# A change to a kernel

A Trainium2 kernel in raw Bass. Each change is traced through the code before it is run; then its result is given, and at the end why.

## The inputs

The reference program's inputs, by name, type and shape:

~~~text
x: float32 [1250, 768]
src: int32 [41250]
dst: int32 [41250]
edge_weight: float32 [41250]
L0_gnn_Wd: float32 [768, 24]
L0_gnn_bd: float32 [24]
L0_gnn_Wu: float32 [24, 768]
L0_gnn_bu: float32 [768]
L0_gnn_W1: float32 [768, 256]
L0_gnn_b1: float32 [256]
L0_gnn_W2: float32 [256, 768]
L0_gnn_b2: float32 [768]
L0_ffn_ln_w: float32 [768]
L0_ffn_w_router: float32 [768, 16]
L0_ffn_wi: float32 [16, 768, 384]
L0_ffn_wo: float32 [16, 384, 768]
L1_gnn_W1: float32 [768, 768]
L1_gnn_a_src1: float32 [8, 96]
L1_gnn_a_dst1: float32 [8, 96]
L1_gnn_b1: float32 [768]
L1_gnn_W2: float32 [768, 768]
L1_gnn_a_src2: float32 [1, 768]
L1_gnn_a_dst2: float32 [1, 768]
L1_gnn_b2: float32 [768]
L1_ffn_Wqk: float32 [768, 1536]
L1_ffn_bqk: float32 [1536]
L1_ffn_Wv: float32 [3, 768, 256]
L1_ffn_bv: float32 [3, 256]
L1_ffn_conv_w: float32 [256, 1, 3]
L1_ffn_conv_b: float32 [256]
L1_ffn_glob: float32 [4, 256]
L1_ffn_pos_bias: float32 [64, 64]
L1_ffn_Wg1: float32 [768, 32]
L1_ffn_bg1: float32 [32]
L1_ffn_Wg2: float32 [32, 3]
L1_ffn_bg2: float32 [3]
L1_ffn_Wp: float32 [768, 768]
L1_ffn_bp: float32 [768]
~~~

## The kernel

This version passes the check below. Parts that the changes do not touch are left out, as marked.

~~~python
import math
from contextlib import ExitStack
import concourse.bass as bass
from concourse import mybir
F32 = mybir.dt.float32
BF16 = mybir.dt.bfloat16
I16 = mybir.dt.int16
I32 = mybir.dt.int32
U16 = mybir.dt.uint16
ALU = mybir.AluOpType
ACT = mybir.ActivationFunctionType
AX = mybir.AxisListType
N, D = 1250, 768
NT, T = 125, 10
K = D // 128
EPC, NC_E, EROWS = 125, 330, 110
EG = NC_E // EROWS
WIN = 25
NWIN = N // WIN
# ... lines 20 to 31 left out
def norm_and_turn(nc, name, src, dst, out, stat, eps_col, ident, ps, lo=None, src_in=None, consts=None, beside=None, banks=range(BANKS), early=None, shift=None):
    with ExitStack() as c:
# ... lines 34 to 50 left out
        def _(dve):
# ... lines 52 to 68 left out
            def norm(i):
# ... lines 70 to 75 left out
                for t in [t for t in by_dve if t // (T // 2) == i]:
                    nc.vector.tensor_scalar(dst[:, t, :], src[:, t, :], stat[:, t, 0:1], stat[:, t, 2:3],
                                            ALU.subtract, ALU.mult).then_inc(normed, 1)
# ... lines 79 to 96 left out
            if lo is not None:
                for g in range(len(groups)):
                    dve.wait_ge(hi_out, g + 1)
                    tensor, bank = place(g, lo)
                    nc.vector.tensor_tensor(tensor, bank, place(g, out)[0].bitcast(F32), ALU.subtract).then_inc(lo_out, 1)
# ... lines 102 to 155 left out
R = 24
# ... lines 157 to 159 left out
    def sb(name, shape, dt=F32):
        words = -(-math.prod(shape[1:]) * (2 if dt in (BF16, I16) else 4) // 32) * 8
        if taken[0] + words > slot.shape[1]:
            return c.enter_context(nc.sbuf_tensor(prefix + name, shape, dt))
        flat = slot[:shape[0], taken[0]:taken[0] + words]
        taken[0] += words
        flat = (flat if dt == F32 else flat.bitcast(dt))[:, 0:math.prod(shape[1:])]
        names = "abcd"[:len(shape) - 1]
        return flat.rearrange(f"p ({' '.join(names)}) -> p {' '.join(names)}", **dict(zip(names, shape[1:]))) if len(names) > 1 else flat
    return sb
def graph_inputs(nc, c, room, slot):
    sb = carve(nc, c, slot, "")
    g = {"wd": sb("c_wd", [128, K, R]), "wu": sb("c_wu", [R, D]), "bd": sb("c_bd", [96, 1]), "bu": sb("c_bu", [128, K]),
         "RT": sb("c_RT", [R + 1, N]), "wuT": sb("c_wuT", [128, K, R + 1]), "wr": sb("c_wr", [R + 1, H_GCN]),
         "w1": room[:, 0:K * H_GCN].rearrange("p (k h) -> p k h", k=K),
         "w2": room[:, K * H_GCN:K * H_GCN + 2 * D].rearrange("p (k d) -> p k d", k=2),
         "b1": room[:NT, 4 * D:4 * D + H_GCN], "b2": room[:NT, 5 * D:6 * D], "spare": room[:, 6 * D:8 * D],
         "raw": sb("g_raw", [EROWS, 2, EG, EPC], I32),
         "row": sb("g_row", [EROWS, 3, EG, EPC])}
    g.update({n: new_sem(nc, c, n) for n in ("edges_in", "low_in", "low_done", "low_out", "w1_in", "w2_in", "wuT_done", "wuT_out", "wr_done", "wr_out")})
    return g
def load_edges(sp, ins, g):
    for i, n in enumerate(("src", "dst")):
        sp.dma_start(g["raw"][:, i, :, :], ins[n].rearrange("(j p e) -> p j e", p=EROWS, e=EPC)).then_inc(g["edges_in"], 16)
    sp.dma_start(g["row"][:, 2, :, :], ins["edge_weight"].rearrange("(j p e) -> p j e", p=EROWS, e=EPC)).then_inc(g["edges_in"], 16)
def load_graph_weights(sp, ins, g):
    sp.dma_start(g["wd"][:], ins["L0_gnn_Wd"].rearrange("(k p) r -> p k r", p=128)).then_inc(g["low_in"], 16)
    sp.dma_start(g["wu"][:], ins["L0_gnn_Wu"]).then_inc(g["low_in"], 16)
    for i in range(len(CHUNKS)):
        sp.dma_start(g["bd"][32 * i:32 * i + R, :], ins["L0_gnn_bd"].rearrange("(r a) -> r a", a=1), allow_slow_non_contiguous=True).then_inc(g["low_in"], 16)
    sp.dma_start(g["bu"][:], ins["L0_gnn_bu"].rearrange("(k p) -> p k", p=128), allow_slow_non_contiguous=True).then_inc(g["low_in"], 16)
    sp.dma_start(g["w1"], ins["L0_gnn_W1"].rearrange("(k p) h -> p k h", p=128)).then_inc(g["w1_in"], 16)
def load_graph_weights_2(sp, ins, g):
    sp.dma_start(g["w2"], ins["L0_gnn_W2"].rearrange("(k p) d -> p k d", p=128)).then_inc(g["w2_in"], 16)
# ... lines 194 to 200 stand in the diff
    tab = {"A": A, "edge": sb("edge", [EPC, 5, NC_E + GR]), "dstf": sb("dstf", [EROWS, EG, EPC]), "srcf": sb("srcf", [EROWS, EG, EPC]), "hi": sb("hi", [EROWS, 2, EG, EPC]),
           "dlim": sb("dlim", [EROWS, 2, EG]), "lo_iota": sb("lo_iota", [EPC, 128], I16), "key_iota": sb("key_iota", [EPC, T, WIN], I16),
           "win_start": sb("win_start", [EPC, NWIN]), "chunk_no": sb("chunk_no", [EROWS, EG]), "zero_b": sb("zero_b", [EPC, 512], BF16),
# ... lines 204 to 210 stand in the diff
def edge_constants(nc, tab, ones):
    nc.gpsimd.memset(ones[:], 1.0).then_inc(tab["iotas"], 1)
    nc.gpsimd.iota(tab["lo_iota"][:], [[1, 128]], base=0, channel_multiplier=0).then_inc(tab["iotas"], 1)
    nc.gpsimd.iota(tab["key_iota"][:], [[N, T], [1, WIN]], base=0, channel_multiplier=0).then_inc(tab["iotas"], 1)
    nc.gpsimd.iota(tab["win_start"][:], [[WIN, NWIN]], base=0, channel_multiplier=0,
                   allow_small_or_imprecise_dtypes=True).then_inc(tab["iotas"], 1)
    nc.gpsimd.iota(tab["chunk_no"][:], [[EROWS, EG]], base=0, channel_multiplier=1,
                   allow_small_or_imprecise_dtypes=True).then_inc(tab["iotas"], 1)
    nc.gpsimd.memset(tab["zero_b"][:], 0.0).then_inc(tab["iotas"], 1)
def edge_rows(nc, dve, low, tab):
    raw, row, srcf, dstf, hi, dlim = low["raw"], low["row"], tab["srcf"], tab["dstf"], tab["hi"], tab["dlim"]
    dve.wait_ge(low["edges_in"], 48)
    nc.vector.tensor_copy(srcf[:], raw[:, 0])
    nc.vector.tensor_copy(dstf[:], raw[:, 1]).then_inc(tab["split"], 1)
    dve.wait_ge(tab["split"], 1)
    nc.vector.tensor_scalar(hi[:, 0], srcf[:], float(NT), None, ALU.is_ge).then_inc(tab["split"], 1)
    for t in range(2, T):
        dve.wait_ge(tab["split"], t)
        nc.vector.scalar_tensor_tensor(hi[:, (t + 1) % 2], srcf[:], float(NT * t), hi[:, t % 2],
# ... lines 230 to 232 left out
    nc.vector.scalar_tensor_tensor(row[:, 0], tile, -float(NT), srcf[:], ALU.mult, ALU.add)
    nc.vector.tensor_reduce(dlim[:, 0], dstf[:], AX.X, ALU.min)
    nc.vector.tensor_reduce(dlim[:, 1], dstf[:], AX.X, ALU.max)
    nc.vector.scalar_tensor_tensor(row[:, 1], tile, float(N), dstf[:], ALU.mult, ALU.add).then_inc(tab["rows_ready"], 1)
def edge_columns(nc, pe, low, tab, ident, ps):
    pe.wait_ge(tab["rows_ready"], 1)
    pe.wait_ge(low["edges_in"], 48)
    for i in range(3):
        for j in range(EG):
            last = nc.tensor.transpose(ps[:EPC, i, j * EROWS:(j + 1) * EROWS], low["row"][:, i, j, :], ident[:EROWS, :EROWS])
    last.then_inc(tab["cols_ready"], 1)
def edge_limits(nc, dve, tab, ps):
    iotas, rows_ready, cols_ready, marks_ready, lim_T, lim_sb, lim_T2, lims = (
        tab[n] for n in ("iotas", "rows_ready", "cols_ready", "marks_ready", "lim_T", "lim_sb", "lim_T2", "lims"))
    dlim, win_start, chunk_no, edge, wrest, wb, meets, part, marks, mark, lim, lim1, lim_i = (
        tab[n] for n in ("dlim", "win_start", "chunk_no", "edge", "wrest", "wb", "meets", "part", "marks", "mark", "lim", "lim1", "lim_i"))
    n = [0]
    def link(ins_):
        n[0] += 1
        ins_.then_inc(tab["limits"], 1)
        dve.wait_ge(tab["limits"], n[0])
    dve.wait_ge(iotas, 6)
    dve.wait_ge(rows_ready, 1)
    for j in range(EG):
        nc.vector.tensor_scalar(part[:, j], win_start[:EROWS], float(WIN - 1), dlim[:, 0, j:j + 1],
                                ALU.add, ALU.is_ge)
    for j in range(EG):
        link(nc.vector.tensor_scalar(meets[:, j], win_start[:EROWS], dlim[:, 1, j:j + 1], None, ALU.is_le))
# ... lines 261 to 263 left out
    link(nc.vector.scalar_tensor_tensor(marks[:, 0], meets[:], float(NC_E), marks[:, 1], ALU.mult, ALU.subtract))
    link(nc.vector.tensor_tensor(marks[:, 1], marks[:, 1], meets[:], ALU.add))
    link(nc.vector.tensor_tensor(mark[:], marks[:, :, 0], marks[:, :, 1], ALU.max))
    nc.vector.tensor_tensor(mark[:], mark[:], marks[:, :, 2], ALU.max).then_inc(marks_ready, 1)
    dve.wait_ge(cols_ready, 1)
    nc.vector.memset(edge[:, :, NC_E:], -1.0)
    nc.vector.tensor_copy(edge[:, 0, 0:NC_E], ps[:EPC, 0, 0:NC_E])
    nc.vector.tensor_copy(edge[:, 4, 0:NC_E], ps[:EPC, 1, 0:NC_E])
    link(nc.vector.tensor_copy(wrest[:], ps[:EPC, 2, 0:NC_E]))
    link(nc.vector.tensor_copy(wb[:], wrest[:]))
    link(nc.vector.tensor_copy(edge[:, 1, 0:NC_E], wb[:]))
    link(nc.vector.tensor_tensor(wrest[:], wrest[:], edge[:, 1, 0:NC_E], ALU.subtract))
    link(nc.vector.tensor_copy(wb[:], wrest[:]))
    link(nc.vector.tensor_copy(edge[:, 2, 0:NC_E], wb[:]))
    link(nc.vector.tensor_tensor(edge[:, 3, 0:NC_E], wrest[:], edge[:, 2, 0:NC_E], ALU.subtract))
    dve.wait_ge(lim_T, 1)
    for i in range(2):
        nc.vector.tensor_reduce(lim[:, i:i + 1], ps[:NWIN, 3, i * 128:i * 128 + EROWS], AX.X, ALU.max).then_inc(lim_sb, 1)
    dve.wait_ge(lim_T2, 1)
    link(nc.vector.tensor_copy(lim1[:, 2:4].rearrange("p a w -> p (a w)"),
                               ps[0:1, 3, 256:256 + 2 * NWIN]))
# ... lines 285 to 292 stand in the diff
    for i in range(2):
        last = nc.tensor.transpose(ps[:NWIN, 3, i * 128:i * 128 + EROWS], tab["mark"][:, i], ident[:EROWS, :EROWS])
    last.then_inc(tab["lim_T"], 1)
    pe.wait_ge(tab["lim_sb"], 2)
    for i in range(2):
        last = nc.tensor.transpose(ps[0:1, 3, 256 + i * NWIN:256 + (i + 1) * NWIN], tab["lim"][:, i:i + 1], ident[:NWIN, :NWIN])
    last.then_inc(tab["lim_T2"], 1)
def low_rank_up_turned(nc, pe, low, ident, ps):
    pe.wait_ge(low["low_in"], 96)
    for k in range(K):
        last = nc.tensor.transpose(ps[:, 3, k * R:(k + 1) * R], low["wu"][:, k * 128:(k + 1) * 128], ident[:R, :R])
    last.then_inc(low["wuT_done"], 1)
def low_rank_up_multiplied(nc, pe, low, ps):
    pe.wait_ge(low["wuT_out"], 2)
    pe.wait_ge(low["w1_in"], 16)
    for k in range(K):
        last = nc.tensor.matmul(ps[:R + 1, 4, 0:H_GCN], low["wuT"][:, k, :], low["w1"][:, k, :],
                                start=(k == 0), stop=(k == K - 1))
    last.then_inc(low["wr_done"], 1)
def low_rank_up_copies(nc, act, low, ps):
    act.wait_ge(low["low_in"], 96)
    nc.scalar.activation(low["wuT"][:, :, R], low["bu"][:], ACT.Copy).then_inc(low["wuT_out"], 1)
    act.wait_ge(low["wuT_done"], 1)
    nc.scalar.activation(low["wuT"][:, :, 0:R], ps[:, 3, 0:K * R].rearrange("p (k r) -> p k r", k=K), ACT.Copy).then_inc(low["wuT_out"], 1)
def low_rank_product_copy(nc, act, low, ps):
    act.wait_ge(low["wr_done"], 1)
    nc.scalar.activation(low["wr"][:], ps[:R + 1, 4, 0:H_GCN], ACT.Copy).then_inc(low["wr_out"], 1)
def dense_graph(nc, low, tab, cst, XT, MT, CT, ps):
    with ExitStack() as c:
        def sb(name, shape, dt=F32):
            return c.enter_context(nc.sbuf_tensor("g_" + name, shape, dt))
# ... lines 324 to 330 stand in the diff
        A = tab["A"]
        G = low["spare"][:EPC, 0:GR * T * WIN // 2].bitcast(BF16).rearrange("p (r g n) -> p r g n", r=2, g=HALF_GR)
# ... lines 333 to 344 stand in the diff
            return r
        def count(eng, r):
            return eng.snap(r, min_val=0, max_val=NWIN * (NC_E // GR + 1))
        def bounds(eng, name):
            pair = [eng.alloc_register(name + n) for n in ("_first", "_end")]
            set_bounds(eng, pair, 0)
            return pair
        def set_bounds(eng, pair, w):
            for r, value in zip(pair, limits(eng, w)):
                eng.reg_mov(r, value)
        def each_window(eng, w, pair, begun, work):
            with eng.Fori(eng.snap(pair[0], min_val=0, max_val=NC_E - 1), eng.snap(pair[1], min_val=1, max_val=NC_E), GR) as ch:
                work(ch, count(eng, begun))
                eng.reg_add(begun, begun, 1)
            set_bounds(eng, pair, w + 1)
        def pairs(x):
            return x.rearrange("p g (m two) -> p g m two", two=2)
        def pair_for_all(x, m):
            return x.unsqueeze(2).broadcast_to([EPC, HALF_GR, m, 2])
        def for_each_chunk(x, m):
            return x.rearrange("p (m two) -> p m two", two=2).unsqueeze(1).broadcast_to([EPC, HALF_GR, m, 2])
        @block.gpsimd
        def _(pool):
# ... lines 368 to 384 stand in the diff
            dve.wait_ge(iotas, 6)
# ... lines 386 to 413 stand in the diff
                for g, (n0, nn) in enumerate(CHUNKS):
                    last = nc.tensor.matmul(ps[32 * g:32 * g + R, 5 + g, 0:nn], low["wd"][:, k, :], XT[:, k, n0:n0 + nn],
                                            start=(k == 0), stop=(k == K - 1))
                    if k == K - 1:
                        last.then_inc(low["low_done"], 1)
            pe.wait_ge(lims, 1)
            pe.wait_ge(iotas, 6)
            pe.sem_inc(used, 2)
            begun = counter(pe, "begun_pe")
            pair = bounds(pe, "bounds_pe")
            def windows(bank):
                sums = ps[:, bank, :]
                def accumulate(ch, at):
                    for h in range(2):
                        pe.wait_ge(hot_dve, at * 2 + (h + 3))
                        pe.wait_ge(hot_act, at * 2 + (h + 2))
                        for g in range(HALF_GR):
                            for i in range(4):
                                off = 256 * (i == 3)
                                last = nc.tensor.matmul(sums[:, off:off + T * WIN], A[:, h, i, g, :], G[:, h, g, :],
# ... lines 434 to 436 left out
            with pe.Fori(0, NWIN // 2) as w2:
                for half in range(2):
                    w = w2 * 2 + half
                    pe.wait_ge(win_out, w + 1)
                    nc.tensor.matmul(ps[:, 5 + half, 0:2], zero_b[:, 0:128], zero_b[:, 0:2], start=True, stop=True).then_inc(win_done, 1)
                    each_window(pe, w, pair, begun, windows(5 + half))
            nc.tensor.matmul(ps[:, 7, 0:2], zero_b[:, 0:128], zero_b[:, 0:2], start=True, stop=True).then_inc(win_done, 1)
        @block.scalar
        def _(act):
# ... lines 446 to 450 left out
            act.sem_inc(win_out, 2)
            act.wait_ge(lims, 1)
            act.sem_inc(hot_act, 1)
            begun = counter(act, "begun_act")
            pair = bounds(act, "bounds_act")
            def last_part(ch, at):
                act.wait_ge(hot_act, at * 2 + 1)
                nc.scalar.activation(act_edges[:], edge[:, 3, bass.ds(ch, GR)], ACT.Copy).then_inc(copied_act, 1)
                act.wait_ge(copied_act, at + 1)
                for h in range(2):
                    act.wait_ge(hot_one, at * 2 + (h + 1))
                    for g in range(HALF_GR):
                        n = h * HALF_GR + g
                        last = nc.scalar.activation(A[:, h, 2, g, :], A[:, h, 3, g, :], ACT.Copy, scale=act_edges[:, n:n + 1])
                    last.then_inc(hot_act, 1)
            def last_parts(w):
                each_window(act, w, pair, begun, last_part)
            def copy_out(w, bank):
                act.wait_ge(win_done, w + 2)
                for i, dense in enumerate((MT, CT)):
                    last = nc.scalar.activation(dense[:, :, bass.ds(w * WIN, WIN)],
                                                ps[:NT, bank, 256 * i:256 * i + T * WIN].rearrange("p (a w) -> p a w", a=T), ACT.Copy)
                last.then_inc(win_out, 1)
            last_parts(0)
            with act.Fori(0, NWIN // 2 - 1) as w2:
# ... lines 476 to 478 left out
            last_parts(NWIN - 1)
            copy_out(NWIN - 2, 5)
            copy_out(NWIN - 1, 6)
def gcn(nc, ins, low, XT, MT, X, W, stat, ones, ps, g, early, XN, eps_col, moe, ring):
    H = H_GCN
    with ExitStack() as c:
        def sb(name, shape, dt=F32):
            return c.enter_context(nc.sbuf_tensor("c_" + name, shape, dt))
        def sem(name):
            return new_sem(nc, c, "c_" + name)
# ... lines 489 to 501 left out
        S = store[:NT, 0:N]
        part_deg = sem("part_deg")
        self_loop, deg_done, std_done, dinv_done = (
            sem("self_loop"), sem("deg_done"), sem("std_done"), sem("dinv_done"))
        hw_done, hw_out, agg_done, agg_out, tmp_done = (
            sem("hw_done"), sem("hw_out"), sem("agg_done"), sem("agg_out"), sem("tmp_done"))
        aggT_done, aggT_out, y_done, y_out, bias_done = (
            sem("aggT_done"), sem("aggT_out"), sem("y_done"), sem("y_out"), sem("bias_done"))
        fold_in = [sem(f"fold_in{i}") for i in range(FR)]
        a_in, multiplied, folded = sem("a_in"), sem("multiplied"), sem("folded")
        mean_done, root_done, rstd_done, shift_done, normed, turned, t_out = (
            sem("mean_done"), sem("root_done"), sem("rstd_done"), sem("shift_done"), sem("normed"), sem("turned"), sem("t_out"))
# ... lines 514 to 516 left out
        def _(sp):
            load_pair(sp, ins, ring, 0)
            sp.wait_ge(hw_done, T)
            for layer in range(2):
                if layer:
                    sp.wait_ge(folded, K)
                for i, key in enumerate(("a_src", "a_dst")):
                    sp.dma_start(g["a"][:, i, :], ins[f"L1_gnn_{key}{layer + 1}"].rearrange("h c -> (h c)").partition_broadcast(128)).then_inc(a_in, 16)
# ... lines 525 to 637 left out
        def _(dve):
# ... lines 639 to 659 left out
            for k in range(K):
# ... lines 661 to 664 left out
                nc.vector.tensor_tensor(prod[:], fold_w[:, k % FR, :].unsqueeze(1).broadcast_to([128, 2, D]), g["a"], ALU.mult).then_inc(multiplied, 1)
# ... lines 666 to 681 left out
            nc.vector.tensor_tensor(moe["wrl"][:], moe["wr"][:], moe["lnwc"][:].unsqueeze(2).broadcast_to([128, K, E_MOE]), ALU.mult).then_inc(moe["wrl_done"], 1)
# ... lines 683 to 713 left out
def wait_for_pair(eng, ring, kind, q):
    j = STREAM.index((kind, q))
    eng.wait_ge(ring["in"][j % SLOTS], 32 * (j // SLOTS + 1))
def route(nc, ins, W, X, XN, XT, stat, eps6, moe, ps, normd, ring, g):
    with ExitStack() as c:
        def sb(name, shape, dt=F32):
            return c.enter_context(nc.sbuf_tensor("r_" + name, shape, dt))
        def sem(name):
            return new_sem(nc, c, "r_" + name)
# ... lines 723 to 736 left out
        made, v, stored = sem("made"), sem("v"), sem("stored")
        msq_done, rms_done, ms_done, scaled, added, logits_done = (
            sem("msq_done"), sem("rms_done"), sem("ms_done"), sem("scaled"), sem("added"), sem("logits_done"))
        lgT_done, lgT_out, lg_done, exp_in, exp_out, oh_done, cum_done, inv_in, inv_done = (
            sem("lgT_done"), sem("lgT_out"), sem("lg_done"), sem("exp_in"),
            sem("exp_out"), sem("oh_done"), sem("cum_done"), sem("inv_in"), sem("inv_done"))
# ... lines 743 to 807 left out
        def _(dve):
            n = [0]
            def link(ins_):
                n[0] += 1
                ins_.then_inc(v, 1)
                dve.wait_ge(v, n[0])
            def wide(a, m=E_MOE):
                return a.unsqueeze(2).broadcast_to([NT, T, m])
            def each(a):
                return a.unsqueeze(1).broadcast_to([NT, T, E_MOE])
# ... lines 818 to 834 left out
            nc.vector.tensor_tensor(lg[:], lg[:], wide(mx[:]), ALU.subtract).then_inc(exp_in, 1)
            dve.wait_ge(made, 2)
            link(nc.vector.tensor_tensor(oh[:], oh[:], each(down[:]), ALU.mult))
            link(nc.vector.tensor_reduce(sc[:], oh[:], AX.X, ALU.max))
            nc.vector.tensor_tensor(oh[:], each(down[:]), wide(sc[:]), ALU.is_equal).then_inc(oh_done, 1)
# ... lines 840 to 853 left out
            link(nc.vector.tensor_scalar(keep[:], p1[:], float(CAP), None, ALU.is_le))
            link(nc.vector.tensor_tensor(kept[:], node[:], keep[:].unsqueeze(1).broadcast_to([NT, 2, T]), ALU.mult))
            for i in range(2):
                nc.vector.tensor_tensor(owner[:, :, i, :], oh[:], wide(kept[:, i, :]), ALU.mult)
            for h in range(2):
                last = nc.vector.tensor_tensor(at_rank[:, :, h, :], rank[:].unsqueeze(1).broadcast_to([NT, T, CAP]),
                                               wide(p1[:], CAP), ALU.is_equal)
# ... lines 861 to 863 left out
            for h in range(2):
                rows = slice(h * CAP, (h + 1) * CAP)
                last = nc.vector.tensor_scalar(tokf[rows, :], tile[rows, :, h], float(NT), None, ALU.mult)
# ... lines 867 to 872 left out
            link(nc.vector.tensor_scalar(empty[:], tokf[:], 0.0, spare_row[:, 0:1], ALU.is_equal, ALU.mult))
            nc.vector.scalar_tensor_tensor(tok_out[:], tokf[:], -1.0, empty[:], ALU.add, ALU.add)
def experts(nc, ins, W, X, XN, XT, stat, eps_col, moe, ps, normd, ring, early, g):
    with ExitStack() as c:
        def sem(name):
            return new_sem(nc, c, "e_" + name)
# ... lines 879 to 885 left out
        gl = [sem(f"gl{q}") for q in range(PAIRS)]
        st = [sem(f"st{i}") for i in range(2)]
        bl = [sem(f"bl{t}") for t in range(T)]
        turned, xgT_out, up_done, relu_out, h_turned, hT_out, dn_done, dn_out, comb = (
            sem("turned"), sem("xgT_out"), sem("up_done"), sem("relu_out"), sem("h_turned"), sem("hT_out"),
            sem("dn_done"), sem("dn_out"), sem("comb"))
        mean_done, root_done, rstd_done, shift_done, normed, row_turned, row_out = (
            sem("mean_done"), sem("root_done"), sem("rstd_done"), sem("shift_done"), sem("normed"), sem("row_turned"), sem("row_out"))
# ... lines 894 to 898 left out
        def stored(eng):
            for i in range(2):
                eng.wait_ge(st[i], 16 * PAIRS // 2)
        def load_back(eng, t):
            for p0, p1 in ROWS:
                eng.dma_start(XN[p0:p1, t, :], normd[t * NT + p0:t * NT + p1, :]).then_inc(bl[t], 16)
# ... lines 905 to 918 left out
        def _(pool):
            for q in range(PAIRS):
                nc.gpsimd.indirect_dma_start(out=xg[:, q, :], out_offset=None, in_=normd[0:N, :],
                                             in_offset=bass.IndirectOffsetOnAxis(ap=tok_i[:, q:q + 1], axis=0)).then_inc(gl[q], 16)
            for q in range(PAIRS):
                pool.wait_ge(gl[q], 16)
            for q in range(PAIRS):
# ... lines 926 to 928 left out
                nc.gpsimd.indirect_dma_start(out=normd[:, :], out_offset=bass.IndirectOffsetOnAxis(ap=tok_out[:, q:q + 1], axis=0),
# ... lines 930 to 1053 left out
def gat_weights(nc, c):
    sb = lambda n, shape: c.enter_context(nc.sbuf_tensor("gat_" + n, shape, F32))
# ... lines 1056 to 1066 left out
def gat_rows(nc, c, name, heads):
    sb = lambda n, shape, dt=F32: c.enter_context(nc.sbuf_tensor(name + n, shape, dt))
# ... lines 1069 to 1093 left out
def row_maximum(nc, dve, rows, MN, h, t):
# ... lines 1095 to 1098 left out
    nc.vector.tensor_tensor_reduce(out=rows["junk"][:], in0=rows["srow"][:, h % SRING, :], in1=MN[:, t, :], scale=1.0, scalar=-BIG,
                                   op0=ALU.subtract, op1=ALU.max, accum_out=rows["mx"][:, h, t:t + 1]).then_inc(rows["mx_done"], 1)
def shift_columns(nc, dve, rows, al, heads, h):
# ... lines 1102 to 1104 left out
    nc.vector.scalar_tensor_tensor(low, m, -1.0, d, ALU.mult, ALU.subtract).then_inc(rows["sv"], 1)
# ... lines 1106 to 1110 left out
def gat_project(nc, name, w, w_in, wa, XT, hx, al, heads, MN, CT, ident, ps, first, rows, ald, abd, X=None, bias=None, P=None):
# ... lines 1112 to 1114 left out
    with ExitStack() as c:
        def sb(n, shape, dt=F32):
            return c.enter_context(nc.sbuf_tensor(name + n, shape, dt))
        def sem(n):
            return new_sem(nc, c, name + n)
        ones_done, bias_in, biased = sem("ones_done"), sem("bias_in"), sem("biased")
        h_done, h_out, m_done, m_out, m_out_dve = sem("h_done"), sem("h_out"), sem("m_done"), sem("m_out"), sem("m_out_dve")
        s_T, s_sb, s_st, al_T, al_sb = sem("s_T"), sem("s_sb"), sem("s_st"), sem("al_T"), sem("al_sb")
        eye_done, c1_done = sem("eye_done"), sem("c1_done")
# ... lines 1124 to 1141 left out
        def mask_copied(eng, i):
            s, q, n = groups[i]
            if on_dve(i):
                eng.wait_ge(m_out_dve, len([j for j in range(i + 1) if on_dve(j)]))
            else:
                eng.wait_ge(m_out, len([j for j in range(i + 1) if not on_dve(j)]))
# ... lines 1148 to 1273 left out
def gat_attention(nc, name, hx, heads, CT, ps, rows, abd, P, out):
    C = D // heads
    PR, GO = P.shape[1], 5
    with ExitStack() as c:
        def sb(n, shape, dt=F32):
            return c.enter_context(nc.sbuf_tensor(name + n, shape, dt))
        def sem(n):
            return new_sem(nc, c, name + n)
        rz = sb("rz", [NT, 2, T])
        v, w_done, o_done, rz_done, o_out = (
            sem("v"), sem("w_done"), sem("o_done"), sem("rz_done"), sem("o_out"))
# ... lines 1285 to 1294 left out
        def _(pe):
            for i, (h, s) in enumerate(steps):
# ... lines 1297 to 1299 left out
                for t in range(T):
                    bank, at = place(h, t)
                    last = nc.tensor.matmul(ps[:NT, bank, at:at + C + 1], P[:, i % PR, t * NT:(t + 1) * NT], hx[:, s, h, :],
                                            start=(s == 0 and t % GO == 0), stop=(s == T - 1), skip_group_check=True)
                last.then_inc(w_done, 1)
                if s == T - 1:
                    pe.wait_ge(w_done, i + 1)
                    pe.sem_inc(o_done, 1)
        @block.scalar
        def _(act):
            act.wait_ge(rows["scol_done"], 2)
            def scale(h, t):
                if t == 0:
                    act.wait_ge(rz_done, h + 1)
                bank, at = place(h, t)
                nc.scalar.activation(out[:, t, h * C:(h + 1) * C], ps[:NT, bank, at:at + C], ACT.Copy,
# ... lines 1316 to 1371 left out
def gat_attention_wide(nc, name, hx, CT, ps, rows, P, X, early):
    half = D // 2
    TOGETHER = 3
    with ExitStack() as c:
        def sem(n):
            return new_sem(nc, c, name + n)
        rz = c.enter_context(nc.sbuf_tensor(name + "rz", [NT, T], F32))
        v, o_done, o_out = sem("v"), sem("o_done"), sem("o_out")
# ... lines 1380 to 1468 left out
HD, E_ATT = 256, 3
F32R = mybir.dt.float32r
def expert_attention(nc, ins, XT, X, ident, ps, out, spare):
# ... lines 1472 to 1476 left out
    with ExitStack() as c:
        def sb(n, shape, dt=F32):
            return c.enter_context(nc.sbuf_tensor("a_" + n, shape, dt))
        def sem(n):
            return new_sem(nc, c, "a_" + n)
# ... lines 1482 to 1485 left out
        cw, cb = sb("cw", [128, 2, 3]), sb("cb", [128, 2])
        bg1 = sb("bg1", [32, 1])
        wg2, bg2 = sb("wg2", [32, E_ATT]), sb("bg2", [NT, E_ATT])
        lg, p, we = (spare[:, i * T * E_ATT:(i + 1) * T * E_ATT].rearrange("p (t e) -> p t e", t=T) for i in range(3))
        c1, c2, mg = (sb(x, [NT, T]) for x in ("c1", "c2", "mg"))
        qkh, qkl = sb("qkh", [128, 4, N + 2], F32R), sb("qkl", [128, 4, N + 2], F32R)
        vh, vl = sb("vh", [NT, T, HD], F32R), sb("vl", [NT, T, HD], F32R)
        E = sb("E", [128, 2, N])
        g1 = E[:32, 1, :]
        PTh, PTl = sb("PTh", [NT, PR, 4, NT + 1], F32R), sb("PTl", [NT, PR, 4, NT + 1], F32R)
        YTh, YTl = sb("YTh", [128, 2, 2, NT + 1], F32R), sb("YTl", [128, 2, 2, NT + 1], F32R)
        early = YTh[:].rearrange("p s m n -> p (s m n)")
        g1h, g1l = (early[:, i * K * 32:(i + 1) * K * 32].rearrange("p (k g) -> p k g", k=K) for i in range(2))
        wg1 = E[:, 0, 0:K * 32].rearrange("p (k g) -> p k g", k=K)
        outs = sb("outs", [NT, 3, HD])
        Y, wbv = outs[:, 0:2, :], outs[:, 2, :]
        bp = outs[:].rearrange("p a n -> p (a n)")
        eye_b, causal_b = sb("eye_b", [NT, NT], BF16), sb("causal_b", [NT, NT], BF16)
        MR = 4
# ... lines 1505 to 1511 stand in the diff
        s_done, m_done, x_done, tr_done, tr_hi, tr_lo, pv_done, y_out, o_done, o_out, stored = (
            sem("s_done"), sem("m_done"), sem("x_done"), sem("tr_done"), sem("tr_hi"), sem("tr_lo"), sem("pv_done"),
            sem("y_out"), sem("o_done"), sem("o_out"), sem("stored"))
        block = c.enter_context(nc.Block(no_gpsimd_drain=True))
        def blocks(i):
            return [(q, min(4, i + 1 - 4 * q)) for q in range(i // 4 + 1)]
        PJ = 12 + T
        order, pt_no, yt_at, pt_at = [], 0, {}, {}
        for e in range(E_ATT):
            for i in range(T + 1):
                if i < T:
                    for q, n in blocks(i):
                        pt_at[e, i, q] = (len(order), pt_no)
                        order.append(("P", e, i, q, n, pt_no))
                        pt_no += 1
                if i >= 1:
                    yt_at[e, i - 1] = len(order)
                    order.append(("Y", e, i - 1))
        score_banks, last_user, used_by, turn_no = {}, {}, {}, 0
# ... lines 1531 to 1547 left out
        V_STEP = {t: i for at in (V_BEFORE, V_AFTER) for i, ts in at.items() for t in ts}
# ... lines 1549 to 1552 left out
        def _(sp):
            def load(dst, src, small=False):
                sp.dma_start(dst, src, allow_slow_non_contiguous=small).then_inc(loaded, 16)
            sp.dma_start(wg1[:], ins["L1_ffn_Wg1"].rearrange("(k p) g -> p k g", p=128)).then_inc(wg1_loaded, 16)
            sp.dma_start(bg1[:], ins["L1_ffn_bg1"].rearrange("(g a) -> g a", a=1), allow_slow_non_contiguous=True).then_inc(bg1_loaded, 16)
# ... lines 1558 to 1587 left out
        def _(pool):
            def split_tile(n):
                pool.wait_ge(wraw[n % 2], 16 * (n // 2 + 1))
                if n >= WR:
                    e, j = divmod(n - WR, WT)
                    if j < 6:
                        pool.wait_ge(pj_done, e * PJ + (3 * j + 3 if j < 4 else PJ))
                    else:
                        pool.wait_ge(o_done, 2 * T * (e + 1))
                nc.gpsimd.tensor_copy(wh[:, n % WR, :], raw[:, n % 2, :]).then_inc(split_h, 1)
                pool.wait_ge(split_h, n + 1)
                nc.gpsimd.tensor_tensor(wl[:, n % WR, :], raw[:, n % 2, :], wh[:, n % WR, :].bitcast(F32),
                                        ALU.subtract).then_inc(split, 1)
            split_tile(0)
            split_tile(1)
            nc.gpsimd.memset(eye_b[:], 0.0).then_inc(masks, 1)
            nc.gpsimd.memset(causal_b[:], 0.0).then_inc(masks, 1)
            pool.wait_ge(masks, 2)
            nc.gpsimd.affine_select(out=eye_b[:], in_=eye_b[:], compare_op=ALU.not_equal, fill=1.0, base=0,
                                    pattern=[[-1, NT]], channel_multiplier=1).then_inc(masks, 1)
            nc.gpsimd.affine_select(out=causal_b[:], in_=causal_b[:], compare_op=ALU.is_ge, fill=-BIG, base=0,
                                    pattern=[[-1, NT]], channel_multiplier=1).then_inc(masks, 1)
# ... lines 1610 to 1615 stand in the diff
                split_tile(n)
            pool.wait_ge(split, E_ATT * WT)
        @block.tensor
        def _(pe):
            def three(out_, a, b, first, last):
                nc.tensor.matmul(out_, a[0], b[0], start=first, stop=False)
                nc.tensor.matmul(out_, a[0], b[1], start=False, stop=False)
                return nc.tensor.matmul(out_, a[1], b[0], start=False, stop=last)
            pe.wait_ge(gsplit, 2)
            for g, (n0, nn) in enumerate(CHUNKS):
                for k in range(K):
                    last = three(ps[:32, 3 + g, 0:nn], (g1h[:, k, :], g1l[:, k, :]),
                                 (xh[:, k, n0:n0 + nn], xl[:, k, n0:n0 + nn]), k == 0, k == K - 1)
                last.then_inc(g1_done, 1)
            def gate_scores():
                pe.wait_ge(g1_out, len(CHUNKS))
                pe.wait_ge(loaded, 16 * 7)
                for t in range(T):
                    last = nc.tensor.matmul(ps[:NT, 3, t * E_ATT:(t + 1) * E_ATT], g1[:, t * NT:(t + 1) * NT], wg2[:],
                                            start=True, stop=True)
                last.then_inc(g2_done, 1)
# ... lines 1637 to 1670 left out
            def scores(e, i):
# ... lines 1672 to 1677 left out
                for q, n in blocks(i):
                    bank = score_banks[i][q]
                    width = n * NT + n % 2
                    for m in range(2):
# ... lines 1682 to 1684 left out
                        if m == 0 and q == i // 4:
                            at = (i - 4 * q) * NT
                            nc.tensor.matmul(ps[:NT, bank, at:at + NT], eye_b[:], causal_b[:], start=False, stop=False,
# ... lines 1688 to 1780 left out
        def _(act):
            act.wait_ge(wg1_loaded, 16)
            nc.scalar.activation(g1h[:], wg1[:], ACT.Copy).then_inc(gsplit, 1)
            act.wait_ge(bg1_loaded, 16)
# ... lines 1785 to 1869 left out
        def _(dve):
            n_link = [0]
            def link(ins_):
                n_link[0] += 1
                ins_.then_inc(v, 1)
                dve.wait_ge(v, n_link[0])
            def each(a, m=E_ATT):
                return a.unsqueeze(2).broadcast_to([NT, T, m])
            for a in (qkh, qkl):
                nc.vector.memset(a[:, :, N:N + 2].bitcast(F32), 0.0)
            dve.wait_ge(gsplit, 1)
            nc.vector.tensor_tensor(g1l[:], wg1[:], g1h[:].bitcast(F32), ALU.subtract).then_inc(gsplit, 1)
            dve.wait_ge(loaded, 16 * 7)
            def gate():
                dve.wait_ge(g2_done, 1)
                link(nc.vector.tensor_tensor(lg[:], ps[:NT, 3, 0:T * E_ATT].rearrange("p (t e) -> p t e", t=T), bg2[:].unsqueeze(1).broadcast_to([NT, T, E_ATT]), ALU.add))
                link(nc.vector.tensor_reduce(mg[:], lg[:], AX.X, ALU.max))
                nc.vector.tensor_tensor(lg[:], lg[:], each(mg[:]), ALU.subtract).then_inc(e_in, 1)
                dve.wait_ge(e_out, 1)
                link(nc.vector.tensor_reduce(mg[:], p[:], AX.X, ALU.add))
                link(nc.vector.reciprocal(mg[:], mg[:]))
                nc.vector.tensor_tensor(p[:], p[:], each(mg[:]), ALU.mult).then_inc(e_in, 1)
                dve.wait_ge(e_out, 2)
                for e in range(E_ATT):
                    a, b = [x for x in range(E_ATT) if x != e]
                    link(nc.vector.tensor_tensor(c1[:], p[:, :, a], p[:, :, e], ALU.is_ge if a < e else ALU.is_gt))
                    link(nc.vector.tensor_tensor(c2[:], p[:, :, b], p[:, :, e], ALU.is_ge if b < e else ALU.is_gt))
                    link(nc.vector.tensor_tensor(c1[:], c1[:], c2[:], ALU.mult))
                    link(nc.vector.tensor_scalar(c1[:], c1[:], -1.0, 1.0, ALU.mult, ALU.add))
# ... lines 1899 to 1905 stand in the diff
                if m == 0:
                    dve.wait_ge(g2_done, 1)
                if m:
                    dve.wait_ge(conv_in, 1)
                    dve.wait_ge(pj_lo, 3)
                link(nc.vector.tensor_scalar(qc, q, cw[:, m, 1:2], cb[:, m:m + 1], ALU.mult, ALU.add))
                link(nc.vector.scalar_tensor_tensor(qc[:, 1:N], q[:, 0:N - 1], cw[:, m, 0:1], qc[:, 1:N], ALU.mult, ALU.add))
                nc.vector.scalar_tensor_tensor(qc[:, 0:N - 1], q[:, 1:N], cw[:, m, 2:3], qc[:, 0:N - 1], ALU.mult,
                                               ALU.add).then_inc(conv_done, 1)
                dve.wait_ge(conv_in, m + 1)
                nc.vector.tensor_tensor(qkl[:, m, 0:N], qc, qkh[:, m, 0:N].bitcast(F32), ALU.subtract).then_inc(pj_lo, 3)
            def maxima(e, i):
                z = e * T + i
                nq = len(blocks(i))
                for q, m in blocks(i):
                    dve.wait_ge(s_done, blocks_before(e, i) + q + 1)
                    last = nc.vector.tensor_reduce(mx[:, z % MR, q:q + 1], ps[:NT, score_banks[i][q], 0:m * NT], AX.X, ALU.max)
                link(last)
                src = mx[:, z % MR, 0:1]
# ... lines 1925 to 1928 left out
            def turned_lo(item):
# ... lines 1930 to 1932 left out
                if item[0] == "P":
                    _, e, i, q, n, no = item
                    nc.vector.tensor_tensor(PTl[:, no % PR, 0:n, 0:NT], bank[:NT, 0:n * NT].rearrange("p (j n) -> p j n", j=n),
                                            PTh[:, no % PR, 0:n, 0:NT].bitcast(F32), ALU.subtract).then_inc(tr_lo, 1)
                else:
                    _, e, i = item
                    z = e * T + i
                    nc.vector.tensor_tensor(YTl[:, z % 2, :, 0:NT], bank[:, 0:2 * NT].rearrange("p (j n) -> p j n", j=2),
                                            YTh[:, z % 2, :, 0:NT].bitcast(F32), ALU.subtract).then_inc(tr_lo, 1)
            def gate_scale(e, i):
# ... lines 1943 to 1949 left out
                nc.vector.tensor_scalar(wbv[:], bv[:, e, :], we[:, i, e:e + 1], None, ALU.mult)
# ... lines 1951 to 1955 left out
                link(nc.vector.tensor_tensor(rs[:, z % 2, 4:5], rs[:, z % 2, 4:5], we[:, i, e:e + 1], ALU.mult))
# ... lines 1957 to 1971 left out
            def projected_lo(e, j):
# ... lines 1973 to 1981 left out
                nc.vector.scalar_tensor_tensor(qkl[:, m, n0:n0 + nn], ps[:, pj_bank(i), 0:nn], bqk[:, b:b + 1],
                                               qkh[:, m, n0:n0 + nn].bitcast(F32), ALU.add, ALU.subtract).then_inc(pj_lo, 1)
            def value_lo(e, t):
                dve.wait_ge(pj_hi, e * PJ + 12 + t + 1)
                nc.vector.tensor_tensor(vl[:, t, :], v_place(t), vh[:, t, :].bitcast(F32), ALU.subtract).then_inc(pj_lo, 1)
# ... lines 1987 to 2022 left out
def program(nc, ins, out):
    with ExitStack() as c:
# ... lines 2025 to 2039 left out
        with ExitStack() as graph:
            CT = graph.enter_context(nc.sbuf_tensor("CT", [NT, T, N], U16))
            g = gat_weights(nc, graph)
            with ExitStack() as early:
# ... lines 2044 to 2046 left out
                for n in ("tok", "tok_out"):
                    moe[n] = early.enter_context(nc.sbuf_tensor("moe_" + n, [128, PAIRS], I32))
# ... lines 2049 to 2115 left out
            hx = by_node(A, D + 1).unsqueeze(2)
# ... lines 2117 to 2156 left out
~~~

## The check

Each version is built for the chip and then run in the instruction-level simulator with its race detector on. The run must end, and the outputs must be finite and agree with the reference within bounds. A version can fail by a data race, a semaphore race, a deadlock, NaN or inf, wrong values, a read of memory that it has not written, or a refusal by the build. The simulator fills memory that was never written with NaN and refuses most reads of bytes that still belong to an earlier tile.

## Change 1, to the kernel above

~~~diff
--- before.py
+++ after.py
@@ -194,7 +194,6 @@
     sp.dma_start(g["b1"], ins["L0_gnn_b1"].partition_broadcast(NT)).then_inc(g["w2_in"], 16)
     sp.dma_start(g["b2"], ins["L0_gnn_b2"].partition_broadcast(NT)).then_inc(g["w2_in"], 16)
 HALF_GR, GR = 4, 8
-PACK = 512
 def edge_tables(nc, c, low, slot):
     sb = carve(nc, c, slot, "g_")
     A = sb("A", [EPC, 2, 4, HALF_GR, 128], BF16)
@@ -204,7 +203,7 @@
            "wrest": sb("wrest", [EPC, NC_E]), "wb": sb("wb", [EPC, NC_E], BF16),
            "meets": sb("meets", [EROWS, EG, NWIN]), "part": sb("part", [EROWS, EG, NWIN]), "marks": sb("marks", [EROWS, 2, EG, NWIN]),
            "mark": sb("mark", [EROWS, 2, NWIN]), "lim": sb("lim", [NWIN, 2]), "lim1": sb("lim1", [1, 4, NWIN]),
-           "lim_i": sb("lim_i", [1, NWIN + 1], I32)}
+           "lim_i": sb("lim_i", [1, 2, NWIN + 1], I32)}
     tab.update({n: new_sem(nc, c, "g_" + n) for n in ("iotas", "split", "rows_ready", "cols_ready", "marks_ready", "lim_T", "lim_sb", "lim_T2",
                                                       "limits", "lims")})
     return tab
@@ -285,8 +284,9 @@
     link(nc.vector.tensor_scalar(lim1[:, 0], lim1[:, 2], -1.0, float(NC_E), ALU.mult, ALU.add))
     link(nc.vector.tensor_scalar(lim1[:, 0], lim1[:, 0], float(NC_E - 1), None, ALU.min))
     link(nc.vector.scalar_tensor_tensor(lim1[:, 1], lim1[:, 0], 1.0, lim1[:, 3], ALU.add, ALU.max))
-    nc.vector.memset(lim_i[:, NWIN:], PACK)
-    nc.vector.scalar_tensor_tensor(lim_i[:, 0:NWIN], lim1[:, 1], float(PACK), lim1[:, 0], ALU.mult, ALU.add).then_inc(lims, 1)
+    nc.vector.memset(lim_i[:, 0, NWIN:], 0)
+    nc.vector.memset(lim_i[:, 1, NWIN:], 1)
+    nc.vector.tensor_copy(lim_i[:, :, 0:NWIN], lim1[:, 0:2]).then_inc(lims, 1)
     dve.wait_ge(lims, 1)
 def edge_marks(nc, pe, tab, ident, ps):
     pe.wait_ge(tab["marks_ready"], 1)
@@ -324,7 +324,8 @@
         def sem(name):
             return new_sem(nc, c, "g_" + name)
         ident = cst["ident"]
-        lo_iota, key_iota, zero_b, edge, lim_i = (tab[n] for n in ("lo_iota", "key_iota", "zero_b", "edge", "lim_i"))
+        lo_iota, key_iota, zero_b, edge, lim_i, win_start = (tab[n] for n in ("lo_iota", "key_iota", "zero_b", "edge", "lim_i", "win_start"))
+        start_col, key_now = sb("start_col", [EPC, 1]), sb("key_now", [EPC, GR])
         mine = sb("mine", [EPC, 2, 3, HALF_GR, 2], BF16)
         key = sb("key", [EPC, 2, HALF_GR, 2], I16)
         act_edges = sb("act_edges", [EPC, GR])
@@ -333,12 +334,11 @@
         iotas, lims = tab["iotas"], tab["lims"]
         hot_one, hot_dve, hot_act, used, win_done, win_out = (
             sem("hot_one"), sem("hot_dve"), sem("hot_act"), sem("used"), sem("win_done"), sem("win_out"))
-        copied, copied_act, moved, hot_key = sem("copied"), sem("copied_act"), sem("moved"), sem("hot_key")
+        copied, copied_act, started, fetched = sem("copied"), sem("copied_act"), sem("started"), sem("fetched")
         block = c.enter_context(nc.Block(no_gpsimd_drain=True))
         def limits(eng, w):
-            both = eng.value_load(lim_i[0:1, bass.ds(w, 1)], min_val=0, max_val=NC_E * (PACK + 1))
-            return (eng.snap(both % PACK, min_val=0, max_val=NC_E - 1),
-                    eng.snap(both // PACK, min_val=1, max_val=NC_E))
+            return (eng.value_load(lim_i[0:1, 0, bass.ds(w, 1)], min_val=0, max_val=NC_E - 1),
+                    eng.value_load(lim_i[0:1, 1, bass.ds(w, 1)], min_val=1, max_val=NC_E))
         def counter(eng, name):
             r = eng.alloc_register(name)
             eng.reg_mov(r, 0)
@@ -368,17 +368,24 @@
             pool.wait_ge(iotas, 6)
             pool.wait_ge(lims, 1)
             pool.sem_inc(hot_dve, 2)
+            pool.sem_inc(copied, 4)
             begun = counter(pool, "begun_pool")
             pair = bounds(pool, "bounds_pool")
             def fetch(ch, at):
+                pool.wait_ge(copied, at * 4 + 4)
+                nc.gpsimd.tensor_copy(key_now[:], edge[:, 4, bass.ds(ch, GR)]).then_inc(fetched, 1)
+                pool.wait_ge(fetched, at + 1)
                 for h in range(2):
                     chunks = bass.ds(ch + h * HALF_GR, HALF_GR)
                     pool.wait_ge(hot_dve, at * 2 + (h + 1))
                     nc.gpsimd.tensor_copy(mine[:, h, :, :, :],
                                           edge[:, 0:3, chunks].unsqueeze(3).broadcast_to([EPC, 3, HALF_GR, 2])).then_inc(copied, 1)
-                    nc.gpsimd.tensor_copy(key[:, h, :, :],
-                                          edge[:, 4, chunks].unsqueeze(2).broadcast_to([EPC, HALF_GR, 2])).then_inc(copied, 1)
+                    nc.gpsimd.tensor_scalar(key[:, h, :, :], key_now[:, h * HALF_GR:(h + 1) * HALF_GR].unsqueeze(2).broadcast_to([EPC, HALF_GR, 2]),
+                                            start_col[:, 0:1], None, ALU.subtract).then_inc(copied, 1)
             with pool.Fori(0, NWIN) as w:
+                pool.wait_ge(copied, count(pool, begun) * 4 + 4)
+                nc.gpsimd.tensor_copy(start_col[:], win_start[:, bass.ds(w, 1)]).then_inc(started, 1)
+                pool.wait_ge(started, pool.snap(w + 1, min_val=1, max_val=NWIN))
                 each_window(pool, w, pair, begun, fetch)
         @block.vector
         def _(dve):
@@ -386,28 +393,21 @@
             dve.wait_ge(lims, 1)
             begun = counter(dve, "begun_dve")
             pair = bounds(dve, "bounds_dve")
-            shifts = counter(dve, "shifts")
-            dve.sem_inc(moved, 1)
             def one_hots(ch, at):
                 for h in range(2):
-                    dve.wait_ge(copied, at * 4 + (2 * h + 2))
+                    dve.wait_ge(copied, at * 4 + (2 * h + 6))
                     dve.wait_ge(used, at * 2 + (h + 1))
                     one = pairs(A[:, h, 3, :, :])
                     nc.vector.tensor_tensor(one, for_each_chunk(lo_iota[:], 64), pair_for_all(mine[:, h, 0], 64),
                                             ALU.is_equal).then_inc(hot_one, 1)
-                    if h == 0:
-                        dve.wait_ge(moved, dve.snap(shifts, min_val=0, max_val=NWIN) + 1)
                     nc.vector.tensor_tensor(pairs(G[:, h, :, :]), for_each_chunk(key_iota[:].rearrange("p a w -> p (a w)"), T * WIN // 2),
-                                            pair_for_all(key[:, h], T * WIN // 2), ALU.is_equal).then_inc(hot_key, 1)
+                                            pair_for_all(key[:, h], T * WIN // 2), ALU.is_equal)
                     dve.wait_ge(hot_one, at * 2 + (h + 1))
                     for p in range(2):
                         last = nc.vector.tensor_tensor(pairs(A[:, h, p, :, :]), one, pair_for_all(mine[:, h, 1 + p], 64), ALU.mult)
                     last.then_inc(hot_dve, 1)
             with dve.Fori(0, NWIN) as w:
                 each_window(dve, w, pair, begun, one_hots)
-                dve.wait_ge(hot_key, count(dve, begun) * 2)
-                nc.vector.tensor_scalar(key_iota[:], key_iota[:], float(WIN), None, ALU.add).then_inc(moved, 1)
-                dve.reg_add(shifts, shifts, 1)
         @block.tensor
         def _(pe):
             for k in range(K):
@@ -1505,7 +1505,7 @@
         mx, rs = sb("mx", [NT, MR, 5]), sb("rs", [NT, 2, 5])
         loaded, wraw, split_h, split, biased = (
             sem("loaded"), [sem("wraw0"), sem("wraw1")], sem("split_h"), sem("split"), sem("biased"))
-        wg1_loaded, bg1_loaded, g2_done = sem("wg1_loaded"), sem("bg1_loaded"), sem("g2_done")
+        wg1_loaded, bg1_loaded, g2_done, gate_done = sem("wg1_loaded"), sem("bg1_loaded"), sem("g2_done"), sem("gate_done")
         masks, gsplit, g1_done, g1_out, e_in, e_out, v = (
             sem("masks"), sem("gsplit"), sem("g1_done"), sem("g1_out"), sem("e_in"), sem("e_out"), sem("v"))
         pj_done, pj_hi, pj_lo, conv_in, conv_done = sem("pj_done"), sem("pj_hi"), sem("pj_lo"), sem("conv_in"), sem("conv_done")
@@ -1610,6 +1610,7 @@
             for n in range(2, 7):
                 split_tile(n)
             pool.wait_ge(loaded, 16 * 7)
+            pool.wait_ge(gate_done, 1)
             for t in range(T):
                 nc.gpsimd.tensor_tensor(X[:, t, :], X[:, t, :], bp[:], ALU.add).then_inc(biased, 1)
             for n in range(7, E_ATT * WT):
@@ -1899,7 +1900,8 @@
                     link(nc.vector.tensor_tensor(we[:, :, e], lg[:, :, e], c1[:], ALU.mult))
                 link(nc.vector.tensor_reduce(mg[:], we[:], AX.X, ALU.add))
                 link(nc.vector.reciprocal(mg[:], mg[:]))
-                link(nc.vector.tensor_tensor(we[:], we[:], each(mg[:]), ALU.mult))
+                nc.vector.tensor_tensor(we[:], we[:], each(mg[:]), ALU.mult).then_inc(gate_done, 1)
+                dve.wait_ge(gate_done, 1)
             def convolve(m):
                 q, qc = E[:, 0, :], E[:, 1, :]
                 dve.wait_ge(pj_hi, 3 * m + 3)
~~~

### Trace

1. The diff, hunk by hunk.
   - `PACK` goes.
   - `lim_i` grows from [1, 51] to [1, 2, 51] I32.
   - `edge_limits` fills row 0 with first chunks, row 1 with ends, and tail entries 0 and 1.
   - `dense_graph` adds `start_col` [125, 1] and `key_now` [125, 8], both fp32. Semaphores `moved` and `hot_key` give way to `started` and `fetched`.
   - `limits` does two `value_load`s in place of one load plus % and //.
   - Pool pre-increments `copied` by 4, copies eight keys, subtracts the window start and writes `key`.
   - DVE waits four higher on `copied` and no longer shifts `key_iota`.
   - `expert_attention` adds `gate_done`, incremented on the last gate instruction; Pool waits for it before adding `bp` to `X`.

2. Limits table. `nc.vector.tensor_copy(lim_i[:, :, 0:NWIN], lim1[:, 0:2])` has shape [1, 2, 50] on both sides and casts fp32 integers to I32. Its source `lim1[:, 1]` comes from a `link`ed instruction, so that write has completed. The two memsets touch element 50 of each row, disjoint from the copy. They carry no increment, but the copy behind them on DVE's strict FIFO carries `lims`. At w = 49, `set_bounds(eng, pair, w + 1)` reads entry 50 and gets 0 and 1, inside the declared ranges. All four engines wait `lims` >= 1 before any load. The row grows 204 bytes, and `carve` falls back to a separate tensor if the slot is full.

3. Register order in `limits`: both values are loaded before either `reg_mov`, and the pair is rewritten only after the `Fori` that used it. There are fewer derived values than before. No printed line still uses `PACK`.

4. Does the new key mean the same? `row[:, 1]` is tile * 1250 + dst, at most 12499, and `win_start` holds 25w in fp32. The result is tile * 1250 + dst - 25w, an exact integer that fits I16. `key_iota` stays 1250t + j with j in 0..24. A false match with t = tile - 1 needs dst - 25w between -1250 and -1226, but the minimum is 0 - 1225. With t = tile + 1 it needs at least 1250, but the maximum is 1249. Padding of -1 gives -1 to -1226, always below 0. Middle window w = 20: dst 510 gives 10 within its tile, column 10, which the old shifted iota (500 + 10) also matched.

5. Who writes the new sources? `win_start` is written on all 125 partitions by the iota counted in `iotas`, and Pool waits `iotas` >= 6. The carve gave it its own words, and no printed line writes it again. `edge[:, 4, bass.ds(ch, GR)]` reaches at most 329 + 8 = 337 of 338 columns; the tail is memset to -1.0 before `lims`. `start_col` and `key_now` are written before their first reads (steps 6 and 7).

6. Pool, first trip. `pool.sem_inc(copied, 4)` stands in Pool's own stream, so the window-top wait for 0*4+4 = 4 passes. `start_col` is copied, `started` becomes 1, and the wait is for w + 1 = 1. In `fetch` at 0, `copied` >= 4 passes; `key_now` is written and `fetched` >= 1 is waited for. For h = 0, `hot_dve` >= 1 is met by the initial 2. The `mine` copy and the key subtraction bring `copied` to 6. h = 1 brings it to 8. At 1 the wait is for 8, that is all four of the previous chunk. So the WAR on `key_now` is closed by `pool.wait_ge(copied, at * 4 + 4)`.

7. Window change: can `start_col` be overwritten while a subtraction still reads it? The wait `count(pool, begun) * 4 + 4` counts every chunk so far. With three chunks done it asks for 16 = 4 + 12, which includes the last subtraction. The copy follows, and the wait on `started` precedes the next read. Pool tensors here are read on the partitions that wrote them, and semaphores stand between producer and consumer, which also satisfies the Trainium skill's GPSIMD warning that consecutive Pool instructions are not a barrier between cores.

8. DVE waits. h = 0 at 0 waits for 6, h = 1 for 8; at 1, 10 and 12. Pool's totals after those halves are 6, 8, 10, 12. Could the sequencer's +4 satisfy a wait in place of a copy? Pool itself waits for 4 before issuing any copy, so the +4 precedes all the others and the counts are unambiguous.

9. Removed waits. `moved` ordered the iota shift before the G comparison, and `hot_key` the comparison before the shift. The shift is gone, so `key_iota` is constant after `iotas`. Did `hot_key` protect anything else? Only DVE waited on it in printed lines. The reuse of `key[:, h]` is guarded by Pool's `hot_dve` >= at*2+h+1, which at (1, 0) asks for 3: initial 2 plus chunk 0's h = 0. That increment sits on the second A product, behind the G comparison in DVE's queue. The Trainium skill's PSUM page calls that queue strict FIFO, and the `hot_one` wait and two products lie between. PE reads G and A behind the same `hot_dve`, at*2+h+3. The DVE write of G still waits for `used`.

10. Deadlock in the loop? Pool's new waits depend only on Pool's completed instructions, apart from `hot_dve`, which lets Pool run one chunk ahead. DVE needs `copied` and `used`; `used` starts at 2. Each window has at least one chunk because the end is at least first + 1. On the last trip, w = 49, `started` >= 50 is met by its own copy.

11. Operand legality. The Pool `tensor_scalar` has an SBUF fp32 source [125, 4, 2] with a zero-step broadcast, an fp32 [125, 1] scalar and an I16 output of the same shape. No PSUM is involved. The two new tensors take 32 bytes each after padding. The semaphore count in this block is unchanged.

12. `gate_done`. DVE increments it once on the final `we` product and waits for it. This replaces a `link`, whose counter simply does not advance, so later links stay consistent. Pool's added wait delays `X` biasing and tiles 7 onward. Can the gate need those tiles? The gate waits `g2_done`, `e_out` and `loaded`; gate scores need `g1_out` and `loaded`. Tiles 0 to 6 are split before Pool blocks. By `split_tile`'s conditions, j 0..3 serve the q/k projections and 4, 5 the values, all available for expert 0; j >= 6 is released by `o_done`, so belongs to the output projection. `gate_scale` reads `we`, so the gate precedes that scaling. The call position and PE's wait for tile 7 are in left-out lines. The printed dependency shows no cycle.

13. Weighing. Keys, counts and buffer reuse all close. The riskiest new access is the rewrite of `start_col` between windows, closed by `pool.wait_ge(copied, count(pool, begun) * 4 + 4)`. The remaining doubt is the unseen placement of the gate call and the extra semaphore. The forecast is that the version passes.

Verdict before the run: it passes the check (chance of passing: 91 in 100).

### Result

The version passed the check. It also gave the right result on a Trainium2 chip.

## Why change 1 passed

A near version failed with a data race:

~~~text
RaceCondition: Single-core race (core 0)
WRITE(g_start_col) without proper synchronization with prior op READ(g_start_col) which is Pool instruction #24, but this WRITE is only synchronized with Pool instructions through #23.
Prior Instruction I-546 :  PL TensorScalarPtr wait:S[g_fetched]>=R[Pool_tmp_528] out=[dt.int16@g_key_set+8:[[16, 125], [1, 8]]] in=[dt.float32@g_key_now_set+4:[[8, 125], [1, 4], [0, 2]], dt.float32@g_start_col_set:[[1, 125], [1, 1]]] op0=AluOpType.subtract reverse0=False op1=AluOpType.bypass reverse1=False apply_transpose=False is_tensor_scalar_addr=False is_scalar_tensor_tensor=False is_tensor_tensor_scan=False negate_second_output=False  update:S[g_copied]++1
[cut]
~~~

From that version to this one (the hunks that bear on the fault; one other is left out):

~~~diff
--- before.py
+++ after.py
@@ -369,7 +369,11 @@
             pool.wait_ge(lims, 1)
             pool.sem_inc(hot_dve, 2)
+            pool.sem_inc(copied, 4)
             begun = counter(pool, "begun_pool")
             pair = bounds(pool, "bounds_pool")
             def fetch(ch, at):
+                pool.wait_ge(copied, at * 4 + 4)
+                nc.gpsimd.tensor_copy(key_now[:], edge[:, 4, bass.ds(ch, GR)]).then_inc(fetched, 1)
+                pool.wait_ge(fetched, at + 1)
                 for h in range(2):
                     chunks = bass.ds(ch + h * HALF_GR, HALF_GR)
@@ -377,9 +381,8 @@
                     nc.gpsimd.tensor_copy(mine[:, h, :, :, :],
                                           edge[:, 0:3, chunks].unsqueeze(3).broadcast_to([EPC, 3, HALF_GR, 2])).then_inc(copied, 1)
-                    nc.gpsimd.tensor_copy(key_now[:, h, :], edge[:, 4, chunks]).then_inc(fetched, 1)
-                    pool.wait_ge(fetched, at * 2 + (h + 1))
-                    nc.gpsimd.tensor_scalar(key[:, h, :, :], key_now[:, h, :].unsqueeze(2).broadcast_to([EPC, HALF_GR, 2]),
+                    nc.gpsimd.tensor_scalar(key[:, h, :, :], key_now[:, h * HALF_GR:(h + 1) * HALF_GR].unsqueeze(2).broadcast_to([EPC, HALF_GR, 2]),
                                             start_col[:, 0:1], None, ALU.subtract).then_inc(copied, 1)
             with pool.Fori(0, NWIN) as w:
+                pool.wait_ge(copied, count(pool, begun) * 4 + 4)
                 nc.gpsimd.tensor_copy(start_col[:], win_start[:, bass.ds(w, 1)]).then_inc(started, 1)
                 pool.wait_ge(started, pool.snap(w + 1, min_val=1, max_val=NWIN))
@@ -393,5 +396,5 @@
             def one_hots(ch, at):
                 for h in range(2):
-                    dve.wait_ge(copied, at * 4 + (2 * h + 2))
+                    dve.wait_ge(copied, at * 4 + (2 * h + 6))
                     dve.wait_ge(used, at * 2 + (h + 1))
                     one = pairs(A[:, h, 3, :, :])
~~~

The weakest place is `start_col`: one [125, 1] buffer, rewritten at every window top, read by every `key` subtraction of the window before. What keeps it right is `pool.wait_ge(copied, count(pool, begun) * 4 + 4)`. Each chunk adds four to `copied` and the start adds four, so after three chunks the wait asks for 16, the last subtraction's own increment included.

The near version lacks that line. There Pool's last subtraction of a window increments `copied`, and the next `start_col` copy follows with no wait on it. The message names this pair: a WRITE of `g_start_col` against a READ by a `TensorScalarPtr` (I-546), Pool instruction #24, with the write synchronized only through #23. That instruction waits on `g_fetched`, writes `g_key_set+8` and reads `g_key_now_set+4`, which fits the h = 1 half.

The `+ 6` in DVE's wait only offsets the initial four; the one `key_now` copy per chunk has its own reuse wait at the head of `fetch`.

The rule is from the message, and the Trainium skill's GPSIMD page agrees in kind: consecutive Pool instructions are no barrier between the Q7 cores. That page measures stale reads across cores; harm from this same-partition overwrite is not run on a chip. The chip pass of this version was run.

The trace in hindsight. Step 7 decided it: it asked whether `start_col` could be overwritten under a reading subtraction and closed it with the window-top wait, 16 = 4 + 12 after three chunks. Step 6 closed the same hazard for `key_now`, and step 8 the shifted DVE counts 6, 8, 10, 12; all recount correctly.

Step 9 says "Only DVE waited on it in printed lines", which holds for `hot_key`, and its reuse count of 3 is right.

Step 12 rested on left-out lines for the gate call and the PE side; the pass settles that no deadlock arises there, and neither the semaphore count of step 11, unchanged in its block, nor the added `gate_done` raised a refusal.

To carry over. When a change adds a single buffer that one Pool instruction rewrites and earlier Pool instructions read, check for a wait on the last reader's completion count before the rewrite, and that any initial offset to that semaphore is added in every other wait on it.
